# A change to a kernel

A Trainium2 kernel in raw Bass. Each change is traced through the code before it is run; then its result is given, and at the end why.

## The inputs

From the reference program:

~~~python
kernel_name = 'mk_hybrid_d1_jaxref_r8_ed8d17'
~~~

The reference program's inputs, by name, type and shape:

~~~text
L0_attn_a_hidden_states: float32 [2, 2048, 128]
L0_attn_a_Wq: float32 [1024, 128]
L0_attn_a_bq: float32 [1024]
L0_attn_a_Wk: float32 [1024, 128]
L0_attn_a_bk: float32 [1024]
L0_attn_a_Wv: float32 [1024, 128]
L0_attn_a_bv: float32 [1024]
L0_attn_a_Wo: float32 [128, 1024]
L0_attn_a_bo: float32 [128]
L0_attn_b_W: float32 [128, 384]
L0_ffn_w_router: float32 [128, 8]
L0_ffn_w1: float32 [8, 128, 512]
L0_ffn_b1: float32 [8, 512]
L0_ffn_w2: float32 [8, 512, 128]
L0_ffn_b2: float32 [8, 128]
~~~

## The kernel

This version passes the check below. Parts that the changes do not touch are left out, as marked.

~~~python
from contextlib import ExitStack
import concourse.bass as bass
from concourse import mybir
F32 = mybir.dt.float32
U32 = mybir.dt.uint32
I32 = mybir.dt.int32
F32R = mybir.dt.float32r
ALU = mybir.AluOpType
ACT = mybir.ActivationFunctionType
AX_X = mybir.AxisListType.X
P = 128
BATCH, SEQ, HID = 2, 2048, 128
TILES = BATCH * SEQ // P
SB_TILES = 4
SB = SB_TILES * P
NSB = TILES // SB_TILES
SB_PER_BATCH = NSB // BATCH
EPS = 1e-5
# ... lines 19 to 25 stand in the diff
GROUP = 2 * P
GROUPS = TILES * P * TOPK // GROUP + EXPERTS
BLOCKS = TILES * P // GROUP
XBLOCKS = (EXPERTS - 1) * BLOCKS + GROUPS
# ... lines 30 to 32 left out
BTILES = SEQ // P
START = 1
# ... lines 35 to 37 left out
    def sb(self, name, shape, dt=F32):
        return self.ctx.enter_context(self.nc.sbuf_tensor(name, shape, dt))
# ... lines 40 to 43 left out
class Chain:
    def __init__(self, eng, sem):
        self.eng, self.sem, self.base, self.n = eng, sem, 0, 0
    def enter(self, start, i, per):
        self.base, self.n = start + i * per, 0
# ... lines 49 to 53 left out
    def link(self, ins):
        self.mark(ins)
        self.wait()
def stand_alone(eng, s):
    eng.sem_inc(s.s_passed, 1)
NORM = "chain var std xn tp"
ROUTE = NORM + " xs lg sh ex both cnt slot total"
EXPERT = "t xT xl w1 w2 h gelu y yT z yo"
# ... lines 62 to 68 stand in the diff
    "last": "chain sum",
}
def window_constants(nc, pool, s):
    nc.gpsimd.memset(s.masks[:, :, :], 0.0).then_inc(s.s_mask, 1)
# ... lines 73 to 83 left out
    nc.gpsimd.memset(s.V[:, :, :, :, :], 1.0)
# ... lines 85 to 92 left out
def combine(nc, ch, s, got, gathered, i):
    ch.eng.wait_ge(gathered[i * SB_TILES // PART], 16 * TOPK * PART)
    for r in range(TOPK):
        for t in range(i * SB_TILES, (i + 1) * SB_TILES):
            ins = nc.vector.scalar_tensor_tensor(s.x[:, t, :], got[:, t, r, :], s.pick[:, t, r:r + 1],
                                                 s.x[:, t, :], ALU.mult, ALU.add)
        ch.link(ins)
def norm_stage(nc, sems, tag, s, first=False, router=False, collect=False):
    split = router and not s.split
    with ExitStack() as ctx:
# ... lines 103 to 107 left out
        tp = m.psum(f"tp{tag}", [P, 2, SB])
        S = s.signals[f"norm{tag}"]
        if router:
            xs = m.sb(f"xs{tag}", [P, 2, SB])
# ... lines 112 to 123 left out
            lg = m.psum(f"lg{tag}", [P, 2, SB])
            cnt = m.psum(f"cnt{tag}", [P, 2, SB])
# ... lines 126 to 137 left out
        if split:
            @block.sync
            def _(sp):
                for to, of in s.late:
                    sp.dma_start(to, of).then_inc(s.s_late, 16)
        @block.vector
        def _(dve):
            ch = Chain(dve, S["chain"])
            wide = [P, SB_TILES, EXPERTS]
            copy = nc.vector.tensor_copy
            def statistics(i):
# ... lines 149 to 155 left out
                ch.link(ins)
                me, mo, ve, vo = (stats[:, r, k] for k in (1, 4, 2, 5))
                ch.mark(nc.vector.tensor_tensor(tmp[:, 0, r], me, mo, ALU.add))
                ch.mark(nc.vector.tensor_tensor(tmp[:, 1, r], me, mo, ALU.subtract))
                ch.link(nc.vector.tensor_tensor(tmp[:, 2, r], ve, vo, ALU.add))
                ch.mark(nc.vector.tensor_scalar(mean[:, r], tmp[:, 0, r], 0.5, None, ALU.mult))
                ch.link(nc.vector.scalar_tensor_tensor(tmp[:, 3, r], tmp[:, 1, r], 0.25, tmp[:, 1, r],
                                                       ALU.mult, ALU.mult))
                ch.link(nc.vector.scalar_tensor_tensor(tmp[:, 4, r], tmp[:, 2, r], 1.0 / HID, tmp[:, 3, r],
                                                       ALU.mult, ALU.add))
                nc.vector.tensor_scalar(tmp[:, 5, r], tmp[:, 4, r], EPS, None, ALU.add).then_inc(S["var"], 1)
            def normalise(i):
                r = tiles(i)
                dve.wait_ge(S["std"], START + i + 1)
                ch.link(nc.vector.reciprocal(rstd[:, r], tmp[:, 0, r]))
                if not router and i >= 2:
                    dve.wait_ge(S["tp"], START + i - 1)
                for k in range(SB_TILES):
                    t = i * SB_TILES + k
                    ins = nc.vector.tensor_scalar(normalised(i)[:, k, :], s.x[:, t, :], mean[:, t:t + 1],
                                                  rstd[:, t:t + 1], ALU.subtract, ALU.mult)
                ins.then_inc(S["xn"], 1)
            def shift(i):
# ... lines 179 to 181 left out
                ch.link(nc.vector.tensor_reduce(red[:, 0, r], logits, AX_X, ALU.max))
                nc.vector.tensor_tensor(sh[:, r, :], logits, red[:, 0, r].unsqueeze(2).to_broadcast(wide),
                                        ALU.subtract).then_inc(S["sh"], 1)
            def choose(i):
                r = tiles(i)
                dve.wait_ge(S["ex"], START + i + 1)
                ch.link(nc.vector.tensor_reduce(red[:, 1, r], ex[:, r, :], AX_X, ALU.add))
                ch.link(nc.vector.reciprocal(red[:, 2, r], red[:, 1, r]))
                ch.link(nc.vector.tensor_tensor(pr[:, r, :], ex[:, r, :],
                                                red[:, 2, r].unsqueeze(2).to_broadcast(wide), ALU.mult))
                for t in range(r.start, r.stop):
                    ins = nc.vector.max(top[:, t, :], pr[:, t, :])
                ch.link(ins)
# ... lines 195 to 197 left out
                ch.link(copy(s.pick[:, r, :], top[:, r, 0:TOPK]))
                ch.link(copy(tf[:, r, :], ti[:, r, :]))
                for k in range(TOPK):
                    ch.mark(nc.vector.tensor_tensor(hot[:, k, r, :], s.iota[:, :].unsqueeze(1).to_broadcast(wide),
                                                    tf[:, r, k:k + 1].to_broadcast(wide), ALU.is_equal))
                ch.wait()
                ch.link(nc.vector.tensor_tensor(both[:, r, :], hot[:, 0, r, :], hot[:, 1, r, :], ALU.add))
                for t in range(r.start, r.stop):
                    ch.link(nc.vector.tensor_tensor(acc[:, t + 1, :], acc[:, t, :], both[:, t, :], ALU.add))
                dve.sem_inc(S["both"], 1)
            def assign(i):
# ... lines 209 to 211 left out
                ch.link(nc.vector.tensor_tensor(place[:, r, :], before,
                                                s.base[:, :].unsqueeze(1).to_broadcast(wide), ALU.add))
# ... lines 214 to 217 left out
                copy(s.slot[:, :, r], slotf[:, :, r]).then_inc(S["slot"], 1)
            def groups():
                dve.wait_ge(S["total"], START + 1)
                ch.link(nc.vector.tensor_scalar(fewi[:, 0, :], cnt[:, 0, 0:EXPERTS], float(GROUP - 1), None, ALU.add))
                ch.link(nc.vector.tensor_scalar(fewi[:, 1, :], fewi[:, 0, :], GROUP.bit_length() - 1, None,
                                                ALU.logical_shift_right))
                ch.link(copy(few[:, 0, :], fewi[:, 1, :]))
                a, step = 0, 1
                while step < EXPERTS:
                    ch.mark(copy(few[:, a + 1, 0:step], few[:, a, 0:step]))
                    ch.link(nc.vector.tensor_tensor(few[:, a + 1, step:], few[:, a, step:],
                                                    few[:, a, 0:EXPERTS - step], ALU.add))
                    a, step = a + 1, 2 * step
                shape = [P, GROUPS, EXPERTS]
                ch.mark(nc.vector.tensor_scalar(few[:, 4, :], few[:, 0, :], -1.0, float(BLOCKS), ALU.mult, ALU.add))
                ch.link(nc.vector.tensor_tensor(past[:, :, :], s.groupno[:, :].unsqueeze(2).to_broadcast(shape),
                                                few[:, a, :].unsqueeze(1).to_broadcast(shape), ALU.is_ge))
                ch.mark(nc.vector.tensor_reduce(emf[:, 0, :], past[:, :, 0:EXPERTS - 1], AX_X, ALU.add))
                ch.link(nc.vector.tensor_tensor(skip[:, :, :], past[:, :, :],
                                                few[:, 4, :].unsqueeze(1).to_broadcast(shape), ALU.mult))
                ch.link(nc.vector.tensor_reduce(emf[:, 1, :], skip[:, :, 0:EXPERTS - 1], AX_X, ALU.add))
                ch.link(nc.vector.tensor_tensor(emf[:, 2, :], emf[:, 1, :], s.groupno[:, :], ALU.add))
                ch.mark(copy(s.emap[:, :], emf[:, 0, :]))
                ch.mark(copy(s.gmap[:, :], emf[:, 2, :]))
                ch.link(nc.vector.tensor_tensor(few[:, 5, :], few[:, a, :], few[:, 0, :], ALU.subtract))
                ch.link(nc.vector.scalar_tensor_tensor(few[:, 6, :], few[:, 5, :], float(GROUP), s.base[:, :],
                                                       ALU.mult, ALU.subtract))
                ch.link(nc.vector.tensor_tensor(
                    picked[:, :, :, :].rearrange("p k t e -> p (k t) e"), hot[:, :, :, :].rearrange("p k t e -> p (k t) e"),
                    few[:, 6, :].unsqueeze(1).to_broadcast([P, TOPK * TILES, EXPERTS]), ALU.mult))
                ch.link(nc.vector.tensor_reduce(yslotf[:, :, :], picked[:, :, :, :], AX_X, ALU.add))
                ch.link(nc.vector.tensor_tensor(yslotf[:, :, :], yslotf[:, :, :], slotf[:, :, :], ALU.add))
                ch.mark(copy(s.yslot[:, :, :], yslotf[:, :, :]))
            if router:
                ch.link(nc.vector.memset(acc[:, 0, :], 0.0))
            for i in range(NSB + 2):
                if router and 0 <= i - 2 < NSB:
                    shift(i - 2)
                if i < NSB:
                    statistics(i)
                if 0 <= i - 1 < NSB:
                    normalise(i - 1)
                if router and 0 <= i - 2 < NSB:
# ... lines 261 to 270 left out
        def _(act):
            if first:
                act.wait_ge(s.s_wqkvo, 64)
                for w, high in ((s.wq, s.wqh), (s.wk, s.wkh)):
                    nc.scalar.copy(high[:, :, :], w[:, :, :]).then_inc(S["high"], 1)
            for i in range(NSB + 2):
                if router and 0 <= i - 2 < NSB:
# ... lines 278 to 280 left out
                if i < NSB:
                    act.wait_ge(S["var"], START + i + 1)
                    nc.scalar.activation(tmp[:, 0, tiles(i)], tmp[:, 5, tiles(i)], ACT.Sqrt).then_inc(S["std"], 1)
                if 0 <= i - 1 < NSB:
                    act.wait_ge(S["tp"], START + i)
                    if router:
                        if i >= 3:
                            act.wait_ge(S["lg"], START + i - 2)
                        nc.scalar.copy(xs[:, (i - 1) % 2, :], tp[:, (i - 1) % 2, :]).then_inc(S["xs"], 1)
                    else:
                        nc.scalar.copy(s.xT[:, (i - 1) * SB:i * SB], tp[:, (i - 1) % 2, :]).then_inc(S["xT"], 1)
            if split:
                act.wait_ge(s.s_late, 48)
                for e in range(EXPERTS):
                    nc.scalar.copy(s.w1h[:, e, :], s.w1[:, e, :]).then_inc(S["high"], 1)
        @block.tensor
        def _(pe):
# ... lines 298 to 300 left out
            def count(i):
# ... lines 302 to 307 left out
                nc.tensor.matmul(to, s.ones[:, :], acc[:, tiles(i), :].rearrange("p t e -> p (t e)"),
                                 start=False, stop=True).then_inc(S["cnt"], 1)
            for i in range(NSB + 1):
                if i < NSB:
# ... lines 312 to 314 left out
                    for t in range(SB_TILES):
                        ins = nc.tensor.transpose(tp[:, i % 2, t * P:(t + 1) * P], normalised(i)[:, t, :],
                                                  s.ident[:, :])
                    ins.then_inc(S["tp"], 1)
                    if router:
# ... lines 320 to 322 left out
                        for t in range(SB_TILES):
                            ins = nc.tensor.matmul(lg[:, i % 2, t * EXPERTS:(t + 1) * EXPERTS],
                                                   xs[:, i % 2, t * P:(t + 1) * P], s.w_router[:, :],
# ... lines 326 to 329 left out
            if router:
                pe.wait_ge(S["slot"], START + NSB - 1)
                nc.tensor.matmul(cnt[:, 0, 0:EXPERTS], s.ones[:, :], acc[:, TILES, :], start=True,
# ... lines 333 to 356 left out
def window_stage(nc, sems, s):
    with ExitStack() as ctx:
        m = Memory(nc, ctx)
        xs = m.sb("xs", [P, SB])
        xh, xl = (m.sb(n, [P, 2, SB], F32R) for n in ("xh", "xl"))
        Q = [m.sb(n, [P, QBUF, SB], F32R) for n in ("Qh", "Ql")]
        sums = m.sb("sums", [P, 2, SB])
        K, V, masks, mask = s.K, s.V, s.masks, s.mask
        lin, rot = s.lin, s.rot
# ... lines 366 to 373 stand in the diff
        ps = m.psum("ps", [P, 2, SB])
        pt = m.psum("pt", [P, 2, 2, 2, P])
        po = m.psum("po", [P, 2, SB])
        pout = m.psum("pout", [P, SB_TILES, P])
        S = s.signals["window"]
# ... lines 379 to 383 left out
        def pos(sb):
            return bass.ts(sb % SB_PER_BATCH, SB)
        @block.tensor
        def _(pe):
            def project(high, low, c, sb):
                for n, (w, x) in enumerate(((high, xh), (high, xl), (low, xh))):
                    ins = nc.tensor.matmul(pj[:, :], w[:, c, :], x[:, bass.ds(sb % 2, 1), :].rearrange("p o t -> p (o t)"),
                                           start=(n == 0), stop=(n == 2))
                return ins
# ... lines 393 to 399 stand in the diff
                project(s.wkh, s.wkl, c, sb).then_inc(S["k_ps"], 1)
            def project_v(v, c):
                pe.wait_ge(S["k_sb"], START + v + 1)
                for t in range(SB_TILES):
                    ins = nc.tensor.matmul(pj[:, t * P:(t + 1) * P], xs[:, t * P:(t + 1) * P], s.wv[:, c, :],
                                           start=True, stop=True)
                ins.then_inc(S["v_ps"], 1)
            def scores(c, b, u, G, first=False):
# ... lines 408 to 410 left out
                for h in range(2):
                    if not first:
                        pe.wait_ge(S["max"], START + 2 * G - 1 + h)
                    r = slice(h * HD, (h + 1) * HD)
# ... lines 415 to 418 left out
            def transposes(b, G, first=False):
                pe.wait_ge(S["p"], START + 2 * G + 2)
                if not first:
                    pe.wait_ge(S["pt"], START + G - 1)
                for h in range(2):
                    for kb in range(2):
                        ins = nc.tensor.transpose(pt[:, b % 2, h, kb, :], sc[:, b % 2, h, kb * P:(kb + 1) * P],
                                                  s.ident[:, :])
                ins.then_inc(S["t"], 1)
            def values(c, b, u, G):
                pe.wait_ge(S["pt"], START + G + 1)
                if b == 0:
# ... lines 431 to 448 stand in the diff
            def project_out(u, c, sb):
# ... lines 450 to 464 stand in the diff
                project_q(v, v, 0, head=True)
                project_k(v, v, 0)
                project_v(v, v)
# ... lines 468 to 470 left out
            with pe.Fori(0, NSB) as sb:
                for c in range(CHUNKS):
                    u, v, vc, vsb = units(sb, c)
                    for b in range(SB_TILES):
                        G = SB_TILES * u + b
                        if b < 2:
                            scores(c, b + 2, u, G + 2)
                        else:
# ... lines 479 to 485 stand in the diff
                        if b == 3:
                            project_v(v, vc)
                        values(c, b, u, G)
                        if b == 1:
                            if vc == 0:
# ... lines 491 to 505 stand in the diff
                    act.wait_ge(S["pv"], START + G - 1)
                nc.scalar.copy(pT[:, b % 2, :, :, :], pt[:, b % 2, :, :, :]).then_inc(S["pt"], 1)
            def read_q(v, c, v0=False):
# ... lines 509 to 511 left out
                nc.scalar.activation(lin[:, 0, :], pj[:, :], ACT.Identity, bias=s.bq[:, c:c + 1]).then_inc(S["q_sb"], 1)
            def read_k(v, c, v0=False):
# ... lines 514 to 516 left out
                nc.scalar.activation(lin[:, 1, :], pj[:, :], ACT.Identity, bias=s.bk[:, c:c + 1]).then_inc(S["k_sb"], 1)
            def high(v, c, which):
                act.wait_ge(S["k_sum" if which else "q_sum"], START + v + 1)
                if which:
                    act.wait_ge(S["k_prev"], START + v + 1)
                to = K[0][:, c, P:] if which else Q[0][:, c % QBUF, :]
                nc.scalar.copy(to, sums[:, which, :]).then_inc(S["k_high" if which else "q_high"], 1)
# ... lines 524 to 533 stand in the diff
                read_q(v, v, v0=(v == 0))
                read_k(v, v, v0=(v == 0))
# ... lines 536 to 555 stand in the diff
                            high(v, vc, 0)
                        if b == 3 and c == 2:
                            act.wait_ge(S["k_ps"], START + CHUNKS * sb)
# ... lines 559 to 565 stand in the diff
            def maxima(c, b, G, first=False):
                dve.wait_ge(S["s"], START + G + 1)
                if not first:
                    dve.wait_ge(S["t"], START + G - 1)
                stand_alone(dve, s)
                for h in range(2):
                    nc.vector.tensor_tensor_reduce(sc[:, b % 2, h, :], ps[:, h, 0:2 * P],
                                                   (mask0 if b == 0 else mask)[:, :], -float(HD) ** -0.5, 3e38,
                                                   ALU.add, ALU.min, mx[:, b % 2, h:h + 1]).then_inc(S["max"], 1)
            def turn(v, sb, which, src, w0):
# ... lines 576 to 578 left out
                stand_alone(dve, s)
                nc.vector.stream_shuffle(rot[:, which, :], lin[:, which, :], swap).then_inc(
                    S["q_sh" if which == 0 else "k_sh"], 1)
                nc.vector.tensor_tensor(lin[:, which, :], lin[:, which, :], s.cos[:, pos(sb)], ALU.mult).then_inc(
                    S["q_cos" if which == 0 else "k_cos"], 1)
            def low(v, c, which):
                dve.wait_ge(S["k_high" if which else "q_high"], START + v + 1)
                to, high = (x[:, c, P:] if which else x[:, c % QBUF, :] for x in ((K if which else Q)[1], (K if which else Q)[0]))
                nc.vector.tensor_tensor(to, sums[:, which, :], high.bitcast(F32), ALU.subtract).then_inc(
                    S["k_rdy" if which else "q_rdy"], 1)
# ... lines 589 to 612 stand in the diff
                turn(v, 0, 0, "q_sb", v == 0)
                turn(v, 0, 1, "k_sb", v == 0)
                keep_v(v, v)
                if v == 0:
                    low(0, 0, 0)
                    low(0, 0, 1)
            maxima(0, 0, 0, first=True)
# ... lines 620 to 626 stand in the diff
                        G = SB_TILES * u + b
                        if b == 2 and c == CHUNKS - 1:
                            ch.link(nc.vector.tensor_copy(mask0[:, :], masks[:, (sb + 1) % SB_PER_BATCH, :]))
                        maxima(c, (b + 2) % SB_TILES, G + 2)
                        if b == 1:
                            low(u + 1, (c + 1) % CHUNKS, 1)
                        if b == 0:
                            low(u + 1, (c + 1) % CHUNKS, 0)
                        if b == 2:
                            turn(v, vsb, 0, "q_sb", False)
# ... lines 637 to 646 stand in the diff
            sp.wait_ge(s.s_zero, 1)
            part = s.xg.rearrange("(n j) (r p) d -> n p (j r) d", n=ZERO_DMAS, p=P)
            for n in range(ZERO_DMAS):
                sp.dma_start(part[n], s.zeros[:, :].unsqueeze(1).to_broadcast(
                    [P, XBLOCKS // ZERO_DMAS * GROUP // P, HID])).then_inc(s.s_zeroed, 16)
            sp.wait_ge(s.s_zeroed, 16 * ZERO_DMAS)
        @block.gpsimd
        def _(pool):
            ch = Chain(pool, S["pool"])
            pool.sem_inc(S["k_rdy"], CHUNKS)
            def low_x(sb):
                pool.wait_ge(S["xh"], START + sb + 1)
                stand_alone(pool, s)
# ... lines 660 to 666 stand in the diff
                stand_alone(pool, s)
                nc.gpsimd.tensor_tensor(rot[:, which, :], rot[:, which, :], s.sin[:, pos(sb)], ALU.mult).then_inc(S["pool"], 1)
                ch.n += 1
                ch.wait()
                pool.wait_ge(S["q_cos" if which == 0 else "k_cos"], START + v + 1)
                pool.wait_ge(S["k_rdy" if which else "q_rdy"], START + v + (CHUNKS if which else 0))
# ... lines 673 to 680 stand in the diff
                nc.gpsimd.tensor_copy(K[1][:, c, 0:P], K[1][:, c, SB:]).then_inc(S["k_prev"], 1)
# ... lines 682 to 687 stand in the diff
            for v in range(2):
                unit(v, v, 0)
            start = ch.base + ch.n
            with pool.Fori(0, NSB) as sb:
                ch.enter(start, sb, 2 * CHUNKS)
                for c in range(CHUNKS):
                    u, v, vc, vsb = units(sb, c)
                    if vc == 0:
                        pool.wait_ge(S["v_ps"], START + CHUNKS * (sb + 1))
                        stand_alone(pool, s)
# ... lines 698 to 704 stand in the diff
        xt = m.sb(f"xt{tag}", [P, 4, GROUP // P, P])
        xh, xl = (m.sb(f"{n}{tag}", [P, 2, GROUP], F32R) for n in ("xh", "xl"))
        w1s = m.sb(f"w1s{tag}", [P, 2, 2, FFN], F32R)
# ... lines 708 to 711 left out
        px = m.psum(f"px{tag}", [P, SB])
        ph = m.psum(f"ph{tag}", [P, 2, HCHUNKS, GROUP])
        py = m.psum(f"py{tag}", [P, 2, SB])
        pz = m.psum(f"pz{tag}", [P, SB])
        S = s.signals[f"experts{tag}"]
# ... lines 717 to 751 left out
        def _(sp):
            def fetch(g, k):
                sp.dma_start(xt[:, k, :, :], rows(s.xg, g)).then_inc(load[k], 16)
            def body(jj, k, gs):
                j = STEP * jj + k
                if not outside(jj, k, STEP):
                    sp.wait_ge(S["t"], START + j + 1)
                    fetch(gs[STEP], k)
                if not outside(jj, k, -1):
                    sp.wait_ge(S["yo"], START + j)
                    store(j - 1, k + 1)
            def store(j, k):
                sp.dma_start(rows(s.yg, j), yo[:, k % 2, :, :]).then_inc(stored[k % 2], 16)
            for k in range(STEP):
                fetch(place(sp, k), k)
            turns(sp, body)
            sp.wait_ge(S["yo"], START + GROUPS)
            store(GROUPS - 1, GROUPS - 1)
            for k in range(2):
                sp.wait_ge(stored[k], 16 * (GROUPS // 2))
        @block.tensor
        def _(pe):
            def turn(j, k, nth):
                pe.wait_ge(load[k % STEP], 16 * nth)
                for r in range(GROUP // P):
                    ins = nc.tensor.transpose(px[:, r * P:(r + 1) * P], xt[:, k % STEP, r, :], s.ident[:, :])
# ... lines 778 to 786 left out
            def turn_back(j, k):
                pe.wait_ge(S["yT"], START + j + 1)
                for r in range(GROUP // P):
                    ins = nc.tensor.transpose(pz[:, r * P:(r + 1) * P], yT[:, k % 2, r * P:(r + 1) * P], s.ident[:, :])
# ... lines 791 to 820 left out
        def _(act):
            def read(j, k):
                act.wait_ge(S["t"], START + j + 1)
                nc.scalar.copy(xh[:, k % 2, :], px[:, 0:GROUP]).then_inc(S["xT"], 1)
            def gelu(j, k, e):
                act.wait_ge(S["h"], START + j + 1)
                for i in range(HCHUNKS):
                    nc.scalar.activation(hT[:, k % 2, i, :], ph[:, k % 2, i, :], ACT.Gelu_apprx_tanh,
                                         bias=s.b1[:, bass.ds(e * HCHUNKS + i, 1)]).then_inc(S["gelu"], 1)
            def body(jj, k, es):
# ... lines 831 to 841 left out
                nc.scalar.activation(yT[:, k % 2, :], py[:, k % 2, 0:GROUP], ACT.Identity,
                                     bias=s.b2[:, bass.ds(es[0], 1)]).then_inc(S["yT"], 1)
# ... lines 844 to 886 left out
def full_stage(nc, sems, s):
    AHEAD = 7
    UBUF = AHEAD + 3
    with ExitStack() as ctx:
# ... lines 891 to 894 left out
        V = m.sb("bV", [P, BTILES, HID + 1])
# ... lines 896 to 899 left out
        pT = m.sb("bpT", [P, 2, 4, P])
# ... lines 901 to 904 left out
        pt = m.psum("bpt", [P, 2, 4, P])
        po = m.psum("bpo", [P, 2, SB])
        S = s.signals["full"]
# ... lines 908 to 914 left out
        def _(pe):
            pe.wait_ge(s.s_late, 48)
            with pe.Fori(0, BATCH) as b:
# ... lines 918 to 937 left out
                def scores(g):
                    i, c, k0, n = chunk[g]
                    if g >= 2:
                        pe.wait_ge(S["copy"], START + NCH * b + g - 1)
                    nc.tensor.matmul(ps[:, g % 2, 0:n * P], qT[:, i * P:(i + 1) * P], kT[:, k0 * P:(k0 + n) * P],
                                     start=True, stop=True).then_inc(S["s"], 1)
                def turn(g):
                    i, c, k0, n = chunk[g]
                    pe.wait_ge(S["p"], START + NCH * b + g + 1)
                    pe.wait_ge(S["pt"], START + NCH * b + max(g - 1, 0))
# ... lines 948 to 950 left out
                def values(g):
                    i, c, k0, n = chunk[g]
                    pe.wait_ge(S["pt"], START + NCH * b + g + 1)
# ... lines 954 to 958 left out
                    ins.then_inc(S["pv"], 1)
# ... lines 960 to 962 left out
                for g in range(NCH):
# ... lines 964 to 969 left out
                    if c == 0 and i > 0:
                        pe.wait_ge(S["pre_sb"], START + (BTILES - 1) * b + max(i - 2, 0))
                        nc.tensor.matmul(pp[:, i % 2, 0:HID + 1], s.ones[:, :], V[:, i - 1, :], start=True,
# ... lines 973 to 975 left out
        def _(act):
            with act.Fori(0, BATCH) as b:
                for a in range(8):
                    act.wait_ge(S["proj"], START + 12 * b + a + 1)
                    if a == 0:
                        act.wait_ge(S["pv"], START + NCH * b)
                    sl = slice(a % 4 * SB, (a % 4 + 1) * SB)
                    if a < 4:
                        ins = nc.scalar.copy(kT[:, sl], pp[:, a % 2, :])
# ... lines 985 to 987 left out
                def copy(g):
                    i, c, k0, n = chunk[g]
                    act.wait_ge(S["s"], START + NCH * b + g + 1)
                    if g >= UBUF:
                        act.wait_ge(S["t"], START + NCH * b + g - UBUF + 1)
                    nc.scalar.copy(U[:, g % UBUF, 0:n * P], ps[:, g % 2, 0:n * P]).then_inc(S["copy"], 1)
                def exponentials(g):
                    i, c, k0, n = chunk[g]
                    bias = st[:, i % UBUF, 1:2]
                    if c == 0:
                        act.wait_ge(S["bias"], START + BTILES * b + i + 1)
                        nc.scalar.activation(st[:, i % UBUF, 2:3], s.ones[:, 0:1], ACT.Exp, scale=-MASKED,
                                             bias=bias).then_inc(S["w0"], 1)
                    sl = U[:, g % UBUF, 0:n * P]
                    nc.scalar.activation(sl, sl, ACT.Exp, scale=-MASKED, bias=bias).then_inc(S["p"], 1)
                def read(g):
                    n = chunk[g][3]
                    act.wait_ge(S["t"], START + NCH * b + g + 1)
                    if g >= 2:
                        act.wait_ge(S["pv"], START + NCH * b + g - 1)
                    nc.scalar.copy(pT[:, g % 2, 0:n, :], pt[:, g % 2, 0:n, :]).then_inc(S["pt"], 1)
                for g in range(AHEAD - 1):
                    copy(g)
                exponentials(0)
                for g in range(NCH):
                    if g + AHEAD - 1 < NCH:
                        copy(g + AHEAD - 1)
# ... lines 1015 to 1018 left out
        def _(dve):
            ch = Chain(dve, S["chain"])
            nc.vector.memset(V[:, :, HID:], 1.0)
            dve.wait_ge(S["tri"], START + 2)
            with dve.Fori(0, BATCH) as b:
                ch.enter(0, b, MARKS)
                dve.wait_ge(S["proj"], START + 12 * b)
                nc.vector.tensor_copy(xs[:, :], s.xT[:, bass.ts(b, SEQ)]).then_inc(S["xs"], 1)
                for a in range(8, 12):
                    dve.wait_ge(S["proj"], START + 12 * b + a + 1)
                    if a == 8:
                        dve.wait_ge(S["pv"], START + NCH * b)
                        dve.wait_ge(S["pre"], START + (BTILES - 1) * b)
                    g = a % 4 * SB_TILES
                    nc.vector.tensor_copy(V[:, g:g + SB_TILES, 0:HID],
                                          pp[:, a % 2, :].rearrange("p (t d) -> p t d", t=SB_TILES)).then_inc(S["v"], 1)
                def take(g):
# ... lines 1036 to 1038 left out
                    dve.wait_ge(S["copy"], START + NCH * b + g + 1)
                    to = U[:, g % UBUF, 0:n * P]
                    if c == 0:
                        ch.link(nc.vector.tensor_tensor(to[:, 0:P], to[:, 0:P], tri[:, :], ALU.mult))
# ... lines 1043 to 1045 left out
                    if c == len(chunks[i]) - 1:
                        ch.wait()
                        ch.link(nc.vector.tensor_reduce(st[:, i % UBUF, 0:1], mn[:, i % UBUF, 0:c + 1], AX_X, ALU.min))
                        nc.vector.tensor_scalar(st[:, i % UBUF, 1:2], st[:, i % UBUF, 0:1], MASKED, None,
                                                ALU.mult).then_inc(S["bias"], 1)
                def finish(i):
                    if i > 0:
# ... lines 1053 to 1055 left out
                        else:
                            nc.vector.tensor_tensor(pre[:, :], pre[:, :], pp[:, i % 2, 0:HID + 1],
                                                    ALU.add).then_inc(S["pre_sb"], 1)
                        dve.wait_ge(S["pre_sb"], START + (BTILES - 1) * b + i)
                    dve.wait_ge(S["pv"], START + NCH * b + first[i + 1])
                    if i > 0:
                        dve.wait_ge(S["w0"], START + BTILES * b + i + 1)
                        ins = nc.vector.scalar_tensor_tensor(oo[:, :], pre[:, :], st[:, i % UBUF, 2:3],
                                                             po[:, i % 2, 0:HID + 1], ALU.mult, ALU.add)
                    else:
                        ins = nc.vector.tensor_copy(oo[:, :], po[:, 0, 0:HID + 1])
                    ins.then_inc(S["o"], 1)
                    dve.wait_ge(S["o"], START + BTILES * b + i + 1)
                    ch.link(nc.vector.reciprocal(st[:, i % UBUF, 3:4], oo[:, HID:]))
                    own = s.x[:, b * BTILES + i, :]
                    ch.mark(nc.vector.scalar_tensor_tensor(own, oo[:, 0:HID], st[:, i % UBUF, 3:4], own,
                                                           ALU.mult, ALU.add))
# ... lines 1073 to 1091 left out
def bass_hybrid(nc, hidden, wq, wk, wv, wo, bq, bk, bv, bo4, wb, w_router, w1, b1, w2, b2, cos, sin, out):
    with ExitStack() as ctx:
# ... lines 1094 to 1106 left out
        s.before = m.sb("before", [P, P])
# ... lines 1108 to 1110 left out
        s.b1 = m.sb("b1", [P, EXPERTS * HCHUNKS])
        s.b2 = m.sb("b2", [P, EXPERTS])
        s.w_router = m.sb("w_router", [P, EXPERTS])
        s.wb = m.sb("wb", [P, 3 * HID])
# ... lines 1115 to 1128 stand in the diff
            a = Memory(nc, actx)
            s.wv, s.wo = (a.sb(n, [P, CHUNKS, P]) for n in ("wv", "wo"))
            s.wqh, s.wql, s.wkh, s.wkl = (a.sb(n, [P, CHUNKS, P], F32R) for n in ("wqh", "wql", "wkh", "wkl"))
# ... lines 1132 to 1138 stand in the diff
            number = a.sb("number", [P, GROUPS], I32)
            s.cos, s.sin = (a.sb(n, [P, SEQ]) for n in ("cos", "sin"))
            tokens = hidden.rearrange("b (t p) d -> p (b t) d", p=P)
            with nc.Block() as block:
                @block.sync
                def _(sp):
                    for i in range(NSB):
                        r = slice(i * SB_TILES, (i + 1) * SB_TILES)
# ... lines 1147 to 1152 stand in the diff
                    for of_stage in s.signals.values():
                        for signal in of_stage.values():
                            pe.sem_inc(signal, START)
                @block.scalar
                def _(act):
                    for to, of in ((s.wq, wq), (s.wk, wk), (s.wv, wv), (s.wo, wo)):
                        act.dma_start(to[:, :, :], of).then_inc(s.s_wqkvo, 16)
                    for to, of in small:
                        act.dma_start(to[:, :], of).then_inc(s.s_small, 16)
                @block.gpsimd
                def _(pool):
                    nc.gpsimd.memset(s.ident[:, :], 0.0).then_inc(s.s_const, 1)
                    pool.wait_ge(s.s_const, 1)
                    nc.gpsimd.affine_select(out=s.ident[:, :], in_=s.ident[:, :], compare_op=ALU.not_equal,
# ... lines 1167 to 1175 left out
                def _(dve):
                    nc.vector.memset(s.zeros[:, :], 0.0).then_inc(s.s_zero, 1)
                    nc.vector.memset(s.ones[:, :], 1.0)
# ... lines 1179 to 1197 left out
def last_stage(nc, sems, s, out, s_out):
    with ExitStack() as ctx:
# ... lines 1200 to 1202 left out
        S = s.signals["last"]
# ... lines 1204 to 1209 left out
        def _(dve):
            ch = Chain(dve, S["chain"])
            for i in range(NSB):
                combine(nc, ch, s, got, gathered, i)
                dve.sem_inc(S["sum"], 1)
        @block.sync
        def _(sp):
            for i in range(NSB):
                sp.wait_ge(S["sum"], START + i + 1)
                r = slice(i * SB_TILES, (i + 1) * SB_TILES)
                sp.dma_start(tokens[:, r, :], s.x[:, r, :]).then_inc(s_out, 16)
            sp.wait_ge(s_out, 16 * NSB)
def kernel(**inputs):
    import numpy as _np
# ... lines 1224 to 1226 left out
    a = {k.removeprefix("L0_"): _np.asarray(v) for k, v in inputs.items()}
    w = _np.arange(P)
    feature = (w // HD) * HD + (w % HD) // 32 * 16 + _np.where(w % 32 < 16, w % 16, HD // 2 + w % 16)
    rows = (_np.arange(CHUNKS)[:, None] * P + feature[None, :]).reshape(-1)
    def transposed(x):
        return x.T.reshape(HID, CHUNKS, P)
    inv = (_np.float32(1.0) / _np.float32(10000.0) ** (_np.arange(0, HD, 2, dtype=_np.float32) / _np.float32(HD)))
    angle = (_np.arange(SEQ, dtype=_np.float32)[None, :] * inv.astype(_np.float32)[feature % 32][:, None])
    sign = _np.where(w % 32 < 16, -1.0, 1.0)[:, None]
    arrays = {
        "hidden": a["attn_a_hidden_states"],
# ... lines 1238 to 1244 stand in the diff
        "sin": (sign * _np.sin(angle.astype(_np.float64))).astype(_np.float32),
    }
    arrays = {f"in_{k}": _np.ascontiguousarray(v) for k, v in arrays.items()}
# ... lines 1248 to 1253 left out
~~~

## The check

Each version is built for the chip and then run in the instruction-level simulator with its race detector on. The run must end, and the outputs must be finite and agree with the reference within bounds. A version can fail by a data race, a semaphore race, a deadlock, NaN or inf, wrong values, a read of memory that it has not written, or a refusal by the build. The simulator fills memory that was never written with NaN and refuses most reads of bytes that still belong to an earlier tile.

## Change 1, to the kernel above

~~~diff
--- before.py
+++ after.py
@@ -19,7 +19,6 @@
 HEADS, HD = 16, 64
 CHUNKS = HEADS * HD // P
 QBUF = 4
-VCOLS = HD + 1
 NEG = -1e30
 EXPERTS, FFN, TOPK = 8, 512, 2
 HCHUNKS = FFN // P
@@ -62,7 +61,7 @@
 SIGNALS = {
     "norm0": NORM + " xT high",
     "window": "xs xh xl q_ps k_ps v_ps q_sb k_sb v_sb q_sh k_sh q_cos k_cos q_sum k_sum q_high k_high q_rdy k_rdy "
-              "k_prev v_prev s max p t pt pv norm oT oT_sb out res chain pool",
+              "k_prev v_prev s max p t pt pv rs rb r r_sb norm out res chain pool",
     "norm1": ROUTE + " high", "experts1": EXPERT,
     "norm2": NORM + " xT", "full": "xs proj qk v s copy u bias p w0 t pt pv pre pre_sb o chain tri",
     "norm3": ROUTE, "experts3": EXPERT,
@@ -366,8 +365,9 @@
         sc = m.sb("sc", [P, 2, 2, 2 * P])
         mx = m.sb("mx", [P, 2, 2])
         pT = m.sb("pT", [P, 2, 2, 2, P])
-        rs = m.sb("rs", [P, 4])
-        on = m.sb("on", [P, SB_TILES, P])
+        ls, rs = (m.sb(n, [P, 2, SB_TILES, 2]) for n in ("ls", "rs"))
+        rb = m.sb("rb", [P, SB_TILES, 2, HD])
+        rT = m.sb("rT", [P, SB])
         oT = m.sb("oT", [P, SB])
         mask0 = m.sb("mask0", [P, 2 * P])
         pj = m.psum("pj", [P, SB])
@@ -393,7 +393,7 @@
             def project_q(v, c, sb, head=False):
                 pe.wait_ge(S["v_sb"], START + v + CHUNKS)
                 if not head:
-                    pe.wait_ge(S["oT_sb"], START + v - 1)
+                    pe.wait_ge(S["r_sb"], START + v - 1)
                 project(s.wqh, s.wql, c, sb).then_inc(S["q_ps"], 1)
             def project_k(v, c, sb):
                 pe.wait_ge(S["q_sb"], START + v + 1)
@@ -431,18 +431,19 @@
                     pe.wait_ge(S["v_sb"], START + u + 1 + CHUNKS)
                     pe.wait_ge(S["v_prev"], START + u + 1)
                 if b == 0:
-                    pe.wait_ge(S["norm"], START + 2 * u)
-                for h in range(2):
-                    for kb in range(2):
-                        ins = nc.tensor.matmul(po[:, b // 2, (b % 2 * 2 + h) * VCOLS:(b % 2 * 2 + h + 1) * VCOLS], pT[:, b % 2, h, kb, :], V[:, c, b + kb, h, :],
-                                               start=(kb == 0), stop=(kb == 1))
+                    pe.wait_ge(S["norm"], START + u)
+                for kb in range(2):
+                    for h in range(2):
+                        ins = nc.tensor.matmul(po[h * HD:(h + 1) * HD, c % 2, b * P:(b + 1) * P], V[:, c, b + kb, h, :],
+                                               pT[:, b % 2, h, kb, :], start=(kb == 0), stop=(kb == 1))
                 ins.then_inc(S["pv"], 1)
-            def turn_out(u):
-                pe.wait_ge(S["norm"], START + 2 * u + 2)
+            def turn_sums(u):
+                pe.wait_ge(S["rb"], START + u + 2)
                 pe.wait_ge(S["v_sb"], START + u + 3 + CHUNKS)
                 for t in range(SB_TILES):
-                    ins = nc.tensor.transpose(pj[:, t * P:(t + 1) * P], on[:, t, :], s.ident[:, :])
-                ins.then_inc(S["oT"], 1)
+                    ins = nc.tensor.transpose(pj[:, t * P:(t + 1) * P],
+                                              rb[:, t, :, :].rearrange("p h d -> p (h d)"), s.ident[:, :])
+                ins.then_inc(S["r"], 1)
             def start_out():
                 nc.tensor.matmul(pout[:, :, :].rearrange("p a b -> p (a b)"), s.ones[0:1, :], s.bo4[0:1, :],
                                  start=True, stop=False, skip_group_check=True)
@@ -450,15 +451,16 @@
                 if c == 0:
                     pe.wait_ge(S["res"], START + sb + 1)
                     start_out()
-                pe.wait_ge(S["oT_sb"], START + u + 2)
+                pe.wait_ge(S["norm"], START + u + 2)
                 for t in range(SB_TILES):
                     ins = nc.tensor.matmul(pout[:, t, :], oT[:, t * P:(t + 1) * P], s.wo[:, c, :],
                                            start=False, stop=(c == CHUNKS - 1), skip_group_check=True)
                 ins.then_inc(S["out"], 1)
             pe.wait_ge(s.s_wqkvo, 64)
             pe.wait_ge(s.s_small, 16 * s.n_small)
-            pe.sem_inc(S["oT"], CHUNKS - 1)
+            pe.sem_inc(S["r"], CHUNKS - 1)
             start_out()
+            nc.tensor.matmul(po[:, 1, :], s.ones[0:1, :], s.bo4[0:1, :], start=True, stop=True)
             pe.wait_ge(S["xs"], START + 1)
             pe.wait_ge(S["xl"], START + 1)
             for v in range(2):
@@ -479,7 +481,7 @@
                             scores((c + 1) % CHUNKS, b - 2, u + 1, G + 2)
                         transposes((b + 1) % SB_TILES, G + 1)
                         if b == 0:
-                            turn_out(u - 1)
+                            turn_sums(u - 1)
                         if b == 2:
                             project_out(u - 1, (c - 1) % CHUNKS, sb)
                             project_k(v, vc, vsb)
@@ -491,15 +493,16 @@
                                 pe.wait_ge(S["xs"], START + vsb + 1)
                                 pe.wait_ge(S["xl"], START + vsb + 1)
                             project_q(v, vc, vsb)
-            turn_out(CHUNKS * NSB - 1)
+            turn_sums(CHUNKS * NSB - 1)
             project_out(CHUNKS * NSB - 1, CHUNKS - 1, NSB - 1)
         @block.scalar
         def _(act):
-            def probabilities(b, G):
+            def probabilities(c, b, G):
                 act.wait_ge(S["max"], START + 2 * G + 2)
                 for h in range(2):
                     nc.scalar.activation(sc[:, b % 2, h, :], sc[:, b % 2, h, :], ACT.Exp, scale=-1.0,
-                                         bias=mx[:, b % 2, h:h + 1]).then_inc(S["p"], 1)
+                                         bias=mx[:, b % 2, h:h + 1],
+                                         accum_out=ls[:, c % 2, b, h:h + 1]).then_inc(S["p"], 1)
             def read_pt(b, G, first=False):
                 act.wait_ge(S["t"], START + G + 1)
                 if not first:
@@ -524,10 +527,10 @@
             def high_x(sb):
                 nc.scalar.copy(xh[:, bass.ds(sb % 2, 1), :].rearrange("p o t -> p (o t)"),
                                s.xT[:, bass.ts(sb % NSB, SB)]).then_inc(S["xh"], 1)
-            def read_out(u, c):
-                act.wait_ge(S["oT"], START + u + 1 + CHUNKS)
-                act.wait_ge(S["out"], START + u + 1)
-                nc.scalar.activation(oT[:, :], pj[:, :], ACT.Identity, bias=s.bv[:, c:c + 1]).then_inc(S["oT_sb"], 1)
+            def read_sums(u):
+                act.wait_ge(S["r"], START + u + 1 + CHUNKS)
+                act.wait_ge(S["norm"], START + u + 1)
+                nc.scalar.copy(rT[:, :], pj[:, :]).then_inc(S["r_sb"], 1)
             act.wait_ge(s.s_small, 16 * s.n_small)
             high_x(0)
             for v in range(2):
@@ -536,20 +539,20 @@
                 high(v, v, 0)
                 if v == 0:
                     high(0, 0, 1)
-            probabilities(0, 0)
-            probabilities(1, 1)
+            probabilities(0, 0, 0)
+            probabilities(0, 1, 1)
             read_pt(0, 0, first=True)
             with act.Fori(0, NSB) as sb:
                 for c in range(CHUNKS):
                     u, v, vc, vsb = units(sb, c)
                     for b in range(SB_TILES):
                         G = SB_TILES * u + b
-                        probabilities((b + 2) % SB_TILES, G + 2)
+                        probabilities((c + (b + 2) // SB_TILES) % CHUNKS, (b + 2) % SB_TILES, G + 2)
                         read_pt((b + 1) % SB_TILES, G + 1)
                         if b == 0:
                             high(u + 1, (c + 1) % CHUNKS, 1)
                         if b == 0:
-                            read_out(u - 1, (c - 1) % CHUNKS)
+                            read_sums(u - 1)
                         if b == 1:
                             read_q(v, vc)
                         if b == 3:
@@ -559,7 +562,7 @@
                             high_x(sb + 1)
                         if b == 2:
                             read_k(v, vc)
-            read_out(CHUNKS * NSB - 1, CHUNKS - 1)
+            read_sums(CHUNKS * NSB - 1)
         @block.vector
         def _(dve):
             ch = Chain(dve, S["chain"])
@@ -589,24 +592,24 @@
             def keep_v(v, c):
                 dve.wait_ge(S["v_ps"], START + v + 1)
                 dve.wait_ge(S["v_prev"], START + v + 1)
-                nc.vector.tensor_copy(V[:, c, 1:, :, 0:HD],
-                                      pj[:, :].rearrange("p (t h d) -> p t h d", t=SB_TILES, h=2)).then_inc(S["v_sb"], 1)
-            def normalise(u, b, G):
-                dve.wait_ge(S["pv"], START + G + 1)
-                pair = po[:, b // 2, 0:4 * VCOLS].rearrange("p (a d) -> p a d", a=4)
-                ch.link(nc.vector.reciprocal(rs[:, :], pair[:, :, HD]))
-                if b == 1:
-                    dve.wait_ge(S["oT"], START + u + CHUNKS)
-                nc.vector.tensor_tensor(
-                    on[:, b - 1:b + 1, :].rearrange("p a (h d) -> p (a h) d", h=2),
-                    pair[:, :, 0:HD],
-                    rs[:, :].unsqueeze(2).to_broadcast([P, 4, HD]), ALU.mult).then_inc(S["norm"], 1)
+                nc.vector.tensor_tensor(V[:, c, 1:, :, :].rearrange("p t h d -> p t (h d)"),
+                                        pj[:, :].rearrange("p (t d) -> p t d", t=SB_TILES),
+                                        s.bv[:, c, :].unsqueeze(1).to_broadcast([P, SB_TILES, P]),
+                                        ALU.add).then_inc(S["v_sb"], 1)
+            def invert(u, c):
+                dve.wait_ge(S["p"], START + 2 * SB_TILES * (u + 1))
+                nc.vector.reciprocal(rs[:, c % 2, :, :], ls[:, c % 2, :, :]).then_inc(S["rs"], 1)
+            def normalise(u, c):
+                dve.wait_ge(S["pv"], START + SB_TILES * (u + 1))
+                dve.wait_ge(S["out"], START + u + 1)
+                dve.wait_ge(S["r_sb"], START + u + 2)
+                nc.vector.tensor_tensor(oT[:, :], po[:, c % 2, :], rT[:, :], ALU.mult).then_inc(S["norm"], 1)
             def add_out(sb):
                 dve.wait_ge(S["out"], START + CHUNKS * sb + 1)
                 own = s.padded[:, bass.ts(sb, SB_TILES), :]
                 nc.vector.tensor_tensor(own, own, pout[:, :, :], ALU.add).then_inc(S["res"], 1)
-            dve.wait_ge(s.s_rope, 32)
-            ch.link(nc.vector.memset(on[:, :, :], 0.0))
+            dve.wait_ge(s.s_rope, 48)
+            nc.vector.memset(rb[:, :, :, :], 1.0).then_inc(S["rb"], 1)
             dve.sem_inc(S["v_sb"], CHUNKS)
             ch.link(nc.vector.tensor_copy(mask0[:, :], masks[:, 0, :]))
             for v in range(2):
@@ -620,7 +623,7 @@
             maxima(0, 1, 1, first=True)
             start = ch.base + ch.n
             with dve.Fori(0, NSB) as sb:
-                ch.enter(start, sb, 2 * CHUNKS + 1)
+                ch.enter(start, sb, 1)
                 for c in range(CHUNKS):
                     u, v, vc, vsb = units(sb, c)
                     for b in range(SB_TILES):
@@ -637,10 +640,13 @@
                             turn(v, vsb, 1, "k_sb", False)
                         if b == 3:
                             keep_v(v, vc)
-                        if b % 2 == 1:
-                            normalise(u, b, G)
+                        if b == 1:
+                            normalise(u - 1, (c - 1) % CHUNKS)
+                        if b == 2:
+                            invert(u, c)
                         if c == 0 and b == 3:
                             add_out(sb)
+            normalise(CHUNKS * NSB - 1, CHUNKS - 1)
             add_out(NSB)
         @block.sync
         def _(sp):
@@ -660,7 +666,7 @@
                 half = [x[:, bass.ds(sb % 2, 1), :].rearrange("p o t -> p (o t)") for x in (xh, xl)]
                 nc.gpsimd.tensor_tensor(half[1], s.xT[:, bass.ts(sb % NSB, SB)], half[0].bitcast(F32),
                                         ALU.subtract).then_inc(S["xl"], 1)
-            pool.wait_ge(s.s_rope, 32)
+            pool.wait_ge(s.s_rope, 48)
             nc.gpsimd.tensor_copy(xs[:, :], s.xT[:, 0:SB]).then_inc(S["xs"], 1)
             def rotate(v, c, sb, which):
                 pool.wait_ge(S["q_sh" if which == 0 else "k_sh"], START + v + 1)
@@ -673,8 +679,14 @@
                 stand_alone(pool, s)
                 nc.gpsimd.tensor_tensor(sums[:, which, :], lin[:, which, :], rot[:, which, :], ALU.add).then_inc(
                     S["k_sum" if which else "q_sum"], 1)
-            def unit(v, c, sb):
-                pool.wait_ge(S["oT"], START + v + 1)
+            def spread(u, c):
+                pool.wait_ge(S["rs"], START + u + 1)
+                pool.wait_ge(S["r"], START + CHUNKS + u)
+                stand_alone(pool, s)
+                nc.gpsimd.tensor_copy(rb[:, :, :, :], rs[:, c % 2, :, :].unsqueeze(3).to_broadcast(
+                    [P, SB_TILES, 2, HD])).then_inc(S["rb"], 1)
+            def unit(v, c, sb, spreads=False):
+                pool.wait_ge(S["r"], START + v + 1)
                 pool.wait_ge(S["k_rdy"], START + v + CHUNKS)
                 stand_alone(pool, s)
                 nc.gpsimd.tensor_copy(K[0][:, c, 0:P], K[0][:, c, SB:])
@@ -682,6 +694,8 @@
                 pool.wait_ge(S["v_sb"], START + v + CHUNKS)
                 stand_alone(pool, s)
                 nc.gpsimd.tensor_copy(V[:, c, 0, :, :], V[:, c, SB_TILES, :, :]).then_inc(S["v_prev"], 1)
+                if spreads:
+                    spread(v - 2, (c - 2) % CHUNKS)
                 rotate(v, c, sb, 0)
                 rotate(v, c, sb, 1)
             low_x(0)
@@ -698,7 +712,7 @@
                         nc.gpsimd.tensor_copy(xs[:, :], s.xT[:, bass.ts((sb + 1) % NSB, SB)]).then_inc(S["xs"], 1)
                     if c == 3:
                         low_x(sb + 1)
-                    unit(v, vc, vsb)
+                    unit(v, vc, vsb, spreads=True)
 def expert_stage(nc, sems, tag, s):
     with ExitStack() as ctx:
         m = Memory(nc, ctx)
@@ -1115,14 +1129,14 @@
         s.ident = m.sb("ident", [P, P])
         s.ones = m.sb("ones", [P, P])
         s.iota = m.sb("iota", [P, EXPERTS])
-        s.bq, s.bk, s.bv = (m.sb(n, [P, CHUNKS]) for n in ("bq", "bk", "bv"))
+        s.bq, s.bk = (m.sb(n, [P, CHUNKS]) for n in ("bq", "bk"))
         s.bo4 = m.sb("bo4", [1, SB])
         s.s_x = [m.sem(f"s_x{i}") for i in range(NSB // 2)]
         s.s_const, s.s_small, s.s_wqkvo, s.s_rope, s.s_late, s_out = (
             m.sem(n) for n in "s_const s_small s_wqkvo s_rope s_late s_out".split())
         s.s_passed = m.sem("s_passed")
         s.signals = {stage: {n: m.sem(f"{stage}_{n}") for n in names.split()} for stage, names in SIGNALS.items()}
-        small = [(s.bq, bq), (s.bk, bk), (s.bv, bv), (s.bo4, bo4), (s.b1, b1), (s.b2, b2), (s.w_router, w_router)]
+        small = [(s.bq, bq), (s.bk, bk), (s.bo4, bo4), (s.b1, b1), (s.b2, b2), (s.w_router, w_router)]
         s.n_small = len(small)
         s.s_zero, s.s_zeroed, s.s_count, s.s_mask = (m.sem(n) for n in ("s_zero", "s_zeroed", "s_count", "s_mask"))
         with ExitStack() as actx:
@@ -1132,7 +1146,8 @@
             s.lin, s.rot = (a.sb(n, [P, 2, SB]) for n in ("lin", "rot"))
             s.wq, s.wk = (x[:, :, :].rearrange("p a (b c) -> p (a b) c", c=P) for x in (s.lin, s.rot))
             s.K = [a.sb(n, [P, CHUNKS, P + SB], F32R) for n in ("Kh", "Kl")]
-            s.V = a.sb("V", [P, CHUNKS, 1 + SB_TILES, 2, VCOLS])
+            s.V = a.sb("V", [P, CHUNKS, 1 + SB_TILES, 2, HD])
+            s.bv = a.sb("bv", [P, CHUNKS, P])
             s.mask = a.sb("mask", [P, 2 * P])
             s.masks = a.sb("masks", [P, SB_PER_BATCH, 2 * P])
             s.zeros = a.sb("zeros", [P, HID])
@@ -1147,6 +1162,7 @@
                         sp.dma_start(s.x[:, r, :], tokens[:, r, :]).then_inc(s.s_x[i // 2], 16)
                     for to, of in ((s.cos, cos), (s.sin, sin)):
                         sp.dma_start(to[:, :], of).then_inc(s.s_rope, 16)
+                    sp.dma_start(s.bv[:, :, :], bv.unsqueeze(0).to_broadcast([P, CHUNKS, P])).then_inc(s.s_rope, 16)
                     sp.dma_start(s.wb[:, :], wb).then_inc(s.s_late, 16)
                 @block.tensor
                 def _(pe):
@@ -1238,7 +1254,7 @@
         "wq": transposed(a["attn_a_Wq"][rows]), "wk": transposed(a["attn_a_Wk"][rows]),
         "wv": transposed(a["attn_a_Wv"]), "wo": a["attn_a_Wo"].T.reshape(CHUNKS, P, HID).transpose(1, 0, 2),
         "bq": a["attn_a_bq"][rows].reshape(CHUNKS, P).T, "bk": a["attn_a_bk"][rows].reshape(CHUNKS, P).T,
-        "bv": a["attn_a_bv"].reshape(CHUNKS, P).T, "bo4": _np.tile(a["attn_a_bo"], SB_TILES)[None, :],
+        "bv": a["attn_a_bv"].reshape(CHUNKS, P), "bo4": _np.tile(a["attn_a_bo"], SB_TILES)[None, :],
         "wb": a["attn_b_W"], "w_router": a["ffn_w_router"], "w1": a["ffn_w1"],
         "b1": a["ffn_b1"].reshape(EXPERTS * HCHUNKS, P).T, "w2": a["ffn_w2"], "b2": a["ffn_b2"].T,
         "cos": _np.cos(angle.astype(_np.float64)).astype(_np.float32),
~~~

### Trace

1. The hunks in order.
 - `VCOLS` goes.
 - Window signals: `oT oT_sb` out, `rs rb r r_sb` in.
 - Buffers: `on` out, `rs` reshaped, `ls`, `rb`, `rT` new.
 - `project_q` waits on `r_sb`.
 - `values` writes `po[h*HD:..., c % 2, b*P:...]`, with V stationary.
 - `turn_out` becomes `turn_sums`; `project_out` waits on `norm`; `r` is seeded, and a matmul fills `po[:, 1, :]`.
 - `probabilities` gains `accum_out=ls`; `read_out` becomes `read_sums` into `rT`.
 - `keep_v` adds `s.bv`; `invert` and a new `normalise` replace the old one; the chain takes 1 per trip.
 - GpSimd gets `spread` inside `unit`.
 - `s.bv` is [P, CHUNKS, P], loaded as a third `s_rope` DMA; the waits go from 32 to 48; the host array loses its transpose.

2. Algebra. The row sum of exponentials replaces the ones column. `transposes` puts keys on partitions, so V [128 keys, 64] as stationary and `pT` [128 keys, 128 queries] give `po` as [d, query]. Head h lands on partitions 64h to 64h+63. `rb[q, t, h, d]` is 1/sum, its transpose is [(h d), q], and `po * rT` therefore has the layout of the old transposed `oT`. Adding `bv` to V before weighting equals adding it after normalisation, because the weights divided by their sum add to one. `wv` columns and `bv` both keep natural order. The first block of a batch sees an older V in slot 0, but its masked exponentials are zero in both `ls` and `po`. The values agree.

3. PSUM banks: `ps` 2, `pt` 2, `po` 2, `pout` 1, `pj` 1, in all 8. Within `values` the order is kb0 h0, kb0 h1, kb1 h0, kb1 h1. Does the second `start` erase the first group's bits? By the Trainium skill's PSUM page, a first matmul clears its bank only over the 32-partition quadrants it writes. Head 0 uses quadrants 0 and 1, head 1 uses 2 and 3. The next b's start comes after both groups have stopped. The sums survive; whether the group check counts quadrants is not printed.

4. `po` reuse. `normalise(w)` leaves `norm` at START+w+2, counting the call with w=-1. `values(u)` at b=0 waits for START+u, which is `normalise(u-2)`, the last reader of that bank. For u=1 the reader is `normalise(-1)` on bank (7 % 2)=1. That bank is filled by `nc.tensor.matmul(po[:, 1, :], s.ones[0:1, :], s.bo4[0:1, :], ...)`, which precedes `turn_sums(-1)` on TensorE, and `normalise(-1)` waits through `r_sb`. TensorE writes bank u % 2 while VectorE reads the other, so no collision.

5. `r`: START+7 after the seed; `turn_sums(w)` leaves START+8+w+1. `turn_sums(-1)` needs `rb` at START+1, given by the memset, and `v_sb` at START+10, given by the seed of 8 plus two `keep_v`. `read_sums(-1)` needs `r` at START+8: met. It leaves `r_sb` at START+1, and `normalise(-1)` waits for START+1. `project_q(v)` waits for START+v-1 = START+u+1, which is `read_sums(u-1)`, so `pj` is free.

6. `rb` has increments from two engines. Can `spread(0)` meet the wait meant for the memset? It waits `S["r"], START + CHUNKS + u`, here START+8, reached only after `turn_sums(-1)` has passed its own wait. In general that wait also protects the transposes' reads of `rb` from `spread(u)`. The two increments are ordered.

7. `ls` and `rs` have two slots by c % 2, and CHUNKS = 8 keeps parity across sb. `invert(u)` waits for `p` at START+8(u+1), both heads of G=4u+3. Activations of unit u+2 start at trip u+1, b=2, after `maxima` of G=4u+8, issued behind `normalise(u)`. That one waited for `r_sb` of u, hence `turn_sums(u)`, `spread(u)` and `rs(u)`. So the old `ls` was read. The same chain, one unit earlier, means `spread(u-2)` has finished before `invert(u)` rewrites its `rs` slot. The argument index `(c + (b + 2) // SB_TILES) % CHUNKS` gives c for b=0,1 and c+1 for b=2,3, matching G+2.

8. Does `spread` inside GpSimd's `unit` make a cycle? Trip u: it needs `invert(u)` at VectorE b=2, which needs activations of G=4u+3 at ScalarE b=1. Besides `maxima`, before it on VectorE stand `turn` for q (needs `read_q` at b=1, needs `project_q` at TensorE b=1), `turn` for k (needs `read_k` at ScalarE b=2, needs `project_k` at TensorE b=2), `normalise(u-1)` (needs `read_sums(u-1)` at ScalarE b=0), `low(u+1)`, whose high parts ScalarE copies from the sums of GpSimd's trip u-1, and at c == CHUNKS - 1 the `mask0` copy, linked on VectorE's own chain. `turn_sums(u-1)` at TensorE b=0 needs `spread(u-1)`, also trip u-1. Only later work, `high(v, vc, 0)` and the rotation sums of v, needs what follows `spread(u)`. The order unwinds on printed lines; `turn`'s first lines are left out.

9. Last trip, u=63: after the loop `turn_sums(63)` needs `rb` at START+65, from `spread(63)`. `normalise(63)` needs `out` at START+64, from `project_out(62)` in trip 63. `project_out(63)` waits for `norm` START+65, and `add_out(8)` for `out` START+65. All are produced.

10. `oT`: `normalise(u)` waits for `out` START+u+1, i.e. `project_out(u-1)`, its last reader. `rT`: `read_sums(u)` waits for `norm` START+u+1, i.e. `normalise(u-1)`. The old waits that went with `on` have no remaining buffer to guard.

11. V slots: GpSimd waits `S["r"], START + v + 1`, reached by `turn_sums(v-8)`, which TensorE issues after all `values` of v-8; the skill's TensorE page has matmuls complete in program order. `keep_v` follows `v_prev`. `s.bv` is read after `s_rope` 48, the sum of three full DMAs.

12. Chain: the removed reciprocals were two links per unit, so 17 becomes 1, the `mask0` link. Operands: `normalise` and `keep_v` each take one PSUM input, and GpSimd touches SBUF only. `rb` adds what `on` freed; `rT` 2 KiB, `bv` about 4 KiB and the two small tiles grow SBUF by about 6 KiB, and the total cannot be formed here.

13. Weighed: no printed fault remains. The riskiest new access is `spread`'s overwrite of `rb` beside the transposes, closed by `pool.wait_ge(S["r"], START + CHUNKS + u)`. Residual doubt lies in SBUF space and the group check on interleaved heads. The forecast is a pass.

Verdict before the run: it passes the check (chance of passing: 82 in 100).

### Result

The version passed the check. It also gave the right result on a Trainium2 chip.

## Why change 1 passed

A near version deadlocked:

~~~text
DeadlockException: Deadlock detected!
simulate(): machine quiescent with 15 timeline(s) still parked — deadlock:
  Core 0: DVE waits for an instruction of its own.
  The program has branches, so an instruction said to be still to come may never run.
  Core 0: DVE is stuck at I-3074 (RegisterAlu, just before kernel.py:575): window_chain (Sem152) is 4 and must be >= 20. DVE I-3061 (TensorCopy, kernel.py:632) adds 1 on each pass of its loop, and DVE is stuck in that loop at I-3074.
[cut]
~~~

From that version to this one:

~~~diff
--- before.py
+++ after.py
@@ -624,5 +624,5 @@
             start = ch.base + ch.n
             with dve.Fori(0, NSB) as sb:
-                ch.enter(start, sb, 2 * CHUNKS + 1)
+                ch.enter(start, sb, 1)
                 for c in range(CHUNKS):
                     u, v, vc, vsb = units(sb, c)
~~~

The easiest place to break is the wait count on VectorE's private chain. The old `normalise` made a `ch.link` on its reciprocal twice per unit, so one trip of the loop raised `window_chain` by 2 * 8 + 1 = 17. The new `invert` and `normalise` signal `rs` and `norm` instead, and only the `mask0` copy at c == CHUNKS - 1 still links. `ch.enter(start, sb, 1)` says exactly that.

The near version kept `ch.enter(start, sb, 2 * CHUNKS + 1)`. Its message fits to the unit. Before the loop the chain has one link (`mask0`), so start is 1. On the second trip the base is 1 + 17 and the link asks for 1 (START) + 18 + 1 = 20. The semaphore holds START 1, the copy before the loop 1, and two trips at 1 each: 4. The message reads "is 4 and must be >= 20" and names the TensorCopy that "adds 1 on each pass". With a stride of 1 the second trip asks for 4. The rule, from the code and confirmed by the message: the stride given to `enter` must equal the increments one trip makes. The body of `Chain.wait` is left out; the message's 20 agrees with START + base + n.

The other new orders, `spread` against `turn_sums` and `po` reuse by parity, also close on printed waits.

The trace in hindsight. Step 12 decided it on the point the near version tests: two links per unit removed, 17 becomes 1, the `mask0` link. It gave this one line and did not run a second trip, where the wrong stride first shows. Steps 4 to 11 close the new buffers and signals, and their recounted values hold, among them START+8 for `r`, START+65 for `rb` and 8(u+1) for `p`.

Step 8 noted that `turn`'s first lines are left out. Step 3 left the group check open and step 12 the SBUF total; the passing run settles both, with the growth recounted at 5904 bytes per partition. The chip run gave the right result as well.

To carry over. When a change removes or replaces chained instructions inside a loop whose waits are computed as start plus trip times a stride, recount the increments one trip makes and compare them with the stride. Work out the wait value on the second trip, since the first trip passes with any stride.
